# Placement of the layer-norm input statistics around the split of the transposed mixing matrix in the Vector engine's per-group schedule

A Trainium2 kernel in raw Bass, reviewed for correctness before it was run.

## The reference

~~~python
import numpy as np
import jax
import jax.numpy as jnp
def _softmax(x, axis=-1):
    return jax.nn.softmax(x, axis=axis)
def _gelu(x):
    return jax.nn.gelu(x, approximate=True)
def _silu(x):
    return jax.nn.silu(x)
def _sigmoid(x):
    return jax.nn.sigmoid(x)
def _layernorm(x, axis=-1, eps=1e-05):
    m = jnp.mean(x, axis=axis, keepdims=True)
    v = jnp.var(x, axis=axis, keepdims=True)
    return (x - m) / jnp.sqrt(v + eps)
def _scatter_add(tgt, idx, src, axis=0):
    return tgt.at[idx].add(src)
def _segment_sum(src, seg, n):
    return jax.ops.segment_sum(src, seg, n)
kernel_name = 'mk_adj_preln_d2_adj_r2_777e24'
def setup_inputs(seed: int=0):
    np.random.seed(seed)
    _w = jnp.asarray
    def _rec_inputs():
        import jax
        import jax.numpy as jnp
        _gk = jax.random.key(seed)
        x = 7.22e-05 + 1 * jax.random.normal(jax.random.fold_in(_gk, 1), (128, 128, 512), jnp.float32)
        _w = (1.0 + jnp.arange(128, dtype=jnp.float32)) ** (-0.5)
        _w = _w / _w.mean()
        _pij = jnp.clip(0.125 * _w[:, None] * _w[None, :], 0.0, 1.0)
        _a = jax.random.uniform(jax.random.fold_in(_gk, 2), (128, 128)) < _pij
        _a = jnp.logical_or(_a, jnp.eye(128, dtype=bool))
        _af = _a.astype(jnp.float32)
        adj = _af
        return (x, adj)
    x, adj = _rec_inputs()
    def _L0_gnn_setup():
        import jax, jax.numpy as jnp
        import numpy as np
        EPS = 1e-08
        def _row_stochastic_causal(A, causal_mask):
            A = A * causal_mask
            deg = jnp.maximum(A.sum(axis=-1, keepdims=True), EPS)
            return A / deg
        key = jax.random.key(seed)
        k = jax.random.split(key, 5)
        B, N, D = (4, 1024, 512)
        s = 1.0 / np.sqrt(D)
        h = jax.random.normal(k[0], (B, N, D), dtype=jnp.float32)
        W_lang = jax.random.normal(k[1], (D, D), dtype=jnp.float32) * s
        W_grav = jax.random.normal(k[2], (D, D), dtype=jnp.float32) * s
        W_V = jax.random.normal(k[3], (D, D), dtype=jnp.float32) * s
        W_O = jax.random.normal(k[4], (D, D), dtype=jnp.float32) * s
        causal_mask = jnp.tril(jnp.ones((N, N), dtype=jnp.float32))
        gate_logit = jnp.zeros((), jnp.float32)
        log_sigma = jnp.zeros((), jnp.float32)
        return {'h': h, 'causal_mask': causal_mask, 'W_lang': W_lang, 'W_grav': W_grav, 'W_V': W_V, 'W_O': W_O, 'gate_logit': gate_logit, 'log_sigma': log_sigma}
    _L0_gnn_all = _L0_gnn_setup()
    _L0_gnn_in = {k: v for k, v in _L0_gnn_all.items() if k in ('W_lang', 'W_grav', 'W_V', 'W_O', 'gate_logit', 'log_sigma')}
    del _L0_gnn_all
    def _L1_gnn_setup():
        import jax, jax.numpy as jnp
        import numpy as np
        DIM = 199
        K_HOP = 3
        def _khop_support(n, k):
            A = np.eye(n, dtype=np.float64)
            idx = np.arange(n)
            A[idx, (idx + 1) % n] = 1.0
            A[(idx + 1) % n, idx] = 1.0
            S = np.linalg.matrix_power(A, k)
            return (S > 0).astype(np.float32)
        key = jax.random.key(seed)
        kx, kk = jax.random.split(key)
        batch, n, f = (128, DIM, 512)
        x = jax.random.normal(kx, (batch, n, f), dtype=jnp.float32)
        support = jnp.asarray(_khop_support(n, K_HOP))
        limit = float(np.sqrt(6.0 / (n + n)))
        kernel = jax.random.uniform(kk, (n, n), minval=-limit, maxval=limit, dtype=jnp.float32)
        bias = jnp.zeros((f,), dtype=jnp.float32)
        return {'x': x, 'support': support, 'kernel': kernel, 'bias': bias}
    _L1_gnn_all = _L1_gnn_setup()
    _L1_gnn_in = {k: v for k, v in _L1_gnn_all.items() if k in ('bias',)}
    del _L1_gnn_all
    return {'x': x, 'adj': adj, 'L0_gnn_W_lang': _L0_gnn_in['W_lang'], 'L0_gnn_W_grav': _L0_gnn_in['W_grav'], 'L0_gnn_W_V': _L0_gnn_in['W_V'], 'L0_gnn_W_O': _L0_gnn_in['W_O'], 'L0_gnn_gate_logit': _L0_gnn_in['gate_logit'], 'L0_gnn_log_sigma': _L0_gnn_in['log_sigma'], 'L1_gnn_bias': _L1_gnn_in['bias']}
def reference(x, adj, L0_gnn_W_lang, L0_gnn_W_grav, L0_gnn_W_V, L0_gnn_W_O, L0_gnn_gate_logit, L0_gnn_log_sigma, L1_gnn_bias):
    import jax
    import jax.numpy as jnp
    def _L0_gnn_ref(h, causal_mask, W_lang, W_grav, W_V, W_O, gate_logit, log_sigma):
        import jax, jax.numpy as jnp
        import numpy as np
        EPS = 1e-08
        def _row_stochastic_causal(A, causal_mask):
            A = A * causal_mask
            deg = jnp.maximum(A.sum(axis=-1, keepdims=True), EPS)
            return A / deg
        z_l = jnp.einsum('bnd,ed->bne', h, W_lang)
        z_g = jnp.einsum('bnd,ed->bne', h, W_grav)
        v = jnp.einsum('bnd,ed->bne', h, W_V)
        N = h.shape[-2]
        not_eye = 1.0 - jnp.eye(N, dtype=h.dtype)
        zn = z_l / jnp.maximum(jnp.linalg.norm(z_l, axis=-1, keepdims=True), EPS)
        A_l = jnp.maximum(jnp.einsum('bnd,bmd->bnm', zn, zn), 0.0) * not_eye
        sq = jnp.sum(z_g * z_g, axis=-1, keepdims=True)
        d2 = jnp.maximum(sq + jnp.swapaxes(sq, -1, -2) - 2.0 * jnp.einsum('bnd,bmd->bnm', z_g, z_g), 0.0)
        sigma = jnp.exp(log_sigma)
        A_g = jnp.exp(-d2 / (2.0 * sigma * sigma)) * not_eye
        K_l = _row_stochastic_causal(A_l, causal_mask)
        K_g = _row_stochastic_causal(A_g, causal_mask)
        w_l = jax.nn.sigmoid(gate_logit)
        K = w_l * K_l + (1.0 - w_l) * K_g
        out = jnp.einsum('bnm,bmd->bnd', K, v)
        return jnp.einsum('bnd,ed->bne', out, W_O)
    def _L1_gnn_ref(x, support, kernel, bias):
        import jax, jax.numpy as jnp
        import numpy as np
        DIM = 199
        K_HOP = 3
        def _khop_support(n, k):
            A = np.eye(n, dtype=np.float64)
            idx = np.arange(n)
            A[idx, (idx + 1) % n] = 1.0
            A[(idx + 1) % n, idx] = 1.0
            S = np.linalg.matrix_power(A, k)
            return (S > 0).astype(np.float32)
        W = support * kernel
        out = jnp.einsum('bnf,nm->bmf', x, W)
        out = out + bias
        return out
    h = jnp.maximum(_layernorm(x, axis=-1), 0.0)
    x = x + _L0_gnn_ref(h, adj, L0_gnn_W_lang, L0_gnn_W_grav, L0_gnn_W_V, L0_gnn_W_O, L0_gnn_gate_logit, L0_gnn_log_sigma)
    h = jnp.maximum(_layernorm(x, axis=-1), 0.0)
    x = x + _L1_gnn_ref(h, adj, adj, L1_gnn_bias)
    return x
_drawn_inputs = setup_inputs
def setup_inputs(seed=0):
    import zlib
    import numpy as np
    out = dict(_drawn_inputs(seed))
    spreads = {'L1_gnn_bias': (0.0, 0.69)}
    factors = {'L0_gnn_W_lang': 8.0}
    for name, (base, spread) in spreads.items():
        noise = np.random.default_rng([zlib.crc32(name.encode()), seed]).standard_normal(out[name].shape)
        drawn = base * np.exp(spread * noise) if base else spread * noise
        out[name] = jnp.asarray(drawn.astype(out[name].dtype))
    for name, factor in factors.items():
        out[name] = (out[name] * factor).astype(out[name].dtype)
    return out
~~~

## The kernel before

This version passed the check below.

Parts that the change does not touch are left out, as marked.

~~~python
from contextlib import ExitStack
import concourse.bass as bass
from concourse import mybir
ALU = mybir.AluOpType
ACT = mybir.ActivationFunctionType
AX = mybir.AxisListType
F32 = mybir.dt.float32
F32R = mybir.dt.float32r
P = 128
GB = 4
SLOTS = 3
BANKS = 4
EPS_LN = 1e-5
EPS = 1e-8
def gnn_pair(nc, x, adj, w_lang, w_grav, w_v, w_o, gate_logit, log_sigma, bias, out):
    B, N, D = x.shape
    assert N == P and B % GB == 0 and D % P == 0 and D <= 512 and D // P == GB
    C = D // P
    NG = B // GB
    TRI = [(a, c) for a in range(C) for c in range(a + 1)]
    SUM, DIFF, SQ, DIFF4, VAR_IN, NEG_MEAN, VAR_BETWEEN, VAR, RSTD, SHIFT = range(10)
    LN_STEPS = 10
    LAST_STEPS = 7
    RN_STEPS = 2
    blk = {ac: n for n, ac in enumerate(TRI)}
    G_USES = 2 * C
    SETUP = C
    PER = G_USES + GB + 2 * GB + GB
    def first_use(i):
        return SETUP + GB + PER * i
    HI_PER = G_USES + 2 * GB
    def first_hi(i):
        return SETUP + GB + HI_PER * i + (C if not isinstance(i, int) or i else 0)
    x_g = x.rearrange("(g b) n d -> g n b d", b=GB)
    out_g = out.rearrange("(g b) n d -> g b n d", b=GB)
    with ExitStack() as ctx:
        def sb(name, shape, dt=F32):
            return ctx.enter_context(nc.sbuf_tensor(name, shape, dt))
        def sem(name):
            return ctx.enter_context(nc.semaphore(name))
# ... lines 41 to 45 left out
        MT = [sb(f"MT_{s}", [P, C, D], F32R) for s in ("hi", "lo")]
# ... lines 47 to 49 left out
        K = sb("K", [P, GB, P])
        KT = [sb(f"KT_{s}", [P, GB, P], F32R) for s in ("hi", "lo")]
# ... lines 52 to 67 left out
        bn2 = sb("bn2", [P, GB, 6])
        ln1 = sb("ln1", [P, LN_STEPS, GB])
        ln2 = sb("ln2", [P, LN_STEPS, GB])
        neg_half = sb("neg_half", [P, GB])
        quarter = sb("quarter", [P, GB])
# ... lines 73 to 89 left out
        rn_dram = nc.dram_tensor("rn_dram", [P, GB], F32).ap()
        ring = ctx.enter_context(nc.psum_tensor("ring", [P, BANKS, 512], F32))
        p_ps = ctx.enter_context(nc.psum_tensor("p_ps", [P, GB, 2, P], F32))
        r_ps = ctx.enter_context(nc.psum_tensor("r_ps", [P, GB, P], F32))
        kt_ps = ctx.enter_context(nc.psum_tensor("kt_ps", [P, GB, P], F32))
        def bank(use):
            return ring[:, use % BANKS]
        side = [p_ps[:, 0:2].rearrange("p b l m -> p (b l m)"), p_ps[:, 2:4].rearrange("p b l m -> p (b l m)"),
                r_ps[:, :, :].rearrange("p b m -> p (b m)"), kt_ps[:, :, :].rearrange("p b m -> p (b m)")]
        x_loaded, consts_loaded = sem("x_loaded"), sem("consts_loaded")
        w_loaded = {s: sem(f"w_loaded_{s}") for s in ("l0", "l1", "l2", "l3", "g", "o", "v")}
        side_hi, side_split = sem("side_hi"), sem("side_split")
# ... lines 102 to 126 left out
        h2_split = sem("h2_split")
        ln1_step, ln2_step = sem("ln1_step"), sem("ln2_step")
        h2_split_dve = sem("h2_split_dve")
        ln2_last = sem("ln2_last")
# ... lines 131 to 137 left out
        def wait_for(eng, sem, count):
            if not isinstance(count, int) or count > 0:
                eng.wait_ge(sem, count)
        block = ctx.enter_context(nc.Block())
        @block.sync
        def _(sp):
            def load_x(g):
                sp.dma_start(x_ring[:, bass.ds(g % SLOTS, 1)].rearrange("p s b d -> p (s b) d"),
                             x_g[bass.ds(g, 1)].rearrange("g n b d -> (g n) b d")).then_inc(x_loaded, 16)
            def store_out(g, use):
                for b in range(GB):
# ... lines 149 to 151 left out
            def spread_norms(g):
# ... lines 153 to 155 left out
                sp.dma_start(rn_cols[:, :, :], rn_dram.unsqueeze(0).to_broadcast([P, P, GB])).then_inc(rn_spread, 16)
            def iteration(i, load=True, store=True, after=True):
                if load:
                    sp.wait_ge(x_loaded, 16 * i + 32)
                    if store:
                        sp.wait_ge(drained, first_use(i) + G_USES + GB)
                    else:
                        sp.wait_ge(w_split, 3 * C)
                    load_x(i + 2)
                if after:
                    spread_norms(i)
                if store:
                    store_out(i - 1, first_use(i) + PER - GB * (1 if after else 2))
            w_rows = w_lang.rearrange("(c p) n -> p c n", p=P)
            for c in range(C):
# ... lines 171 to 174 left out
            sp.dma_start(raw_v, w_v.rearrange("(c p) n -> p c n", p=P)).then_inc(w_loaded["v"], 16)
            sp.wait_ge(x_loaded, 16)
            load_x(1)
            iteration(0, store=False)
# ... lines 179 to 181 left out
            iteration(NG - 2, load=False)
            iteration(NG - 1, load=False, after=False)
            store_out(NG - 1, first_use(NG))
            sp.wait_ge(out_stored, 16 * GB * NG)
        @block.gpsimd
        def _(pool):
# ... lines 188 to 197 left out
            def std_factors(g, bn, bn_done, t, step):
# ... lines 199 to 201 left out
                pool.tensor_tensor(t[:, SQ], bn[:, :, 2], bn[:, :, 5], ALU.add).then_inc(step, 1)
                pool.wait_ge(step, LN_STEPS * g + 3)
                pool.tensor_tensor(t[:, DIFF4], t[:, DIFF], quarter[:, :], ALU.mult).then_inc(step, 1)
                pool.tensor_scalar(t[:, VAR_IN], t[:, SQ], 1.0 / D, EPS_LN, ALU.mult, ALU.add).then_inc(step, 1)
                pool.tensor_scalar(t[:, NEG_MEAN], t[:, SUM], -0.5, None, ALU.mult).then_inc(step, 1)
                pool.wait_ge(step, LN_STEPS * g + 4)
                pool.tensor_tensor(t[:, VAR_BETWEEN], t[:, DIFF4], t[:, DIFF], ALU.mult).then_inc(step, 1)
                pool.wait_ge(step, LN_STEPS * g + 7)
                pool.tensor_tensor(t[:, VAR], t[:, VAR_BETWEEN], t[:, VAR_IN], ALU.add).then_inc(step, 1)
                pool.wait_ge(step, LN_STEPS * g + 8)
                pool.tensor_tensor(t[:, RSTD], t[:, VAR], neg_half[:, :], ALU.pow).then_inc(step, 1)
                pool.wait_ge(step, LN_STEPS * g + 9)
                pool.tensor_tensor(t[:, SHIFT], t[:, NEG_MEAN], t[:, RSTD], ALU.mult).then_inc(step, 1)
            def norm1(g):
                wait_for(pool, h_ready, GB * g)
                std_factors(g, bn1, bn1_done, ln1, ln1_step)
            def add_bias(g, b):
                if b == 0:
# ... lines 220 to 234 left out
            def row_norms(g, steps):
# ... lines 236 to 239 left out
                pool.tensor_tensor(wr[:, :, :], rn_lg, w8[:, :, :], ALU.mult).then_inc(rn_step, 1)
            def iteration(i, before=True, after=True):
                if after:
                    norm1(i + 1)
                if before:
                    for b in range(GB // 2):
                        add_bias(i - 1, b)
                    norm2(i - 1)
                if after:
                    diagonal(i)
                if not after:
                    row_norms(i, 3)
                if before:
                    for b in range(GB // 2, GB):
                        add_bias(i - 1, b)
                if after:
                    row_norms(i, 2)
                if before:
# ... lines 258 to 264 left out
            with pool.Fori(2, NG - 1) as i:
                iteration(i)
            iteration(NG - 1, after=False)
            g = NG - 1
            def last_factors(q):
                b0, b1 = q * GB // 2, (q + 1) * GB // 2
                pool.wait_ge(ln2_last, LAST_STEPS * (q + 1))
                pool.tensor_tensor(ln2[:, RSTD, b0:b1], ln2[:, VAR, b0:b1], neg_half[:, b0:b1], ALU.pow)\
                    .then_inc(ln2_rstd, 1)
                pool.wait_ge(ln2_rstd, 2 * q + 1)
                pool.tensor_tensor(ln2[:, SHIFT, b0:b1], ln2[:, NEG_MEAN, b0:b1], ln2[:, RSTD, b0:b1], ALU.mult)\
                    .then_inc(ln2_rstd, 1)
            last_factors(0)
# ... lines 278 to 283 left out
        def _(act):
# ... lines 285 to 288 left out
            def apply_norm1(g, wait_free=True):
                act.wait_ge(ln1_step, LN_STEPS * (g + 1))
                if wait_free:
                    act.wait_ge(t_done, GB * g)
# ... lines 293 to 296 left out
            def t_hi(g, b, n):
                act.wait_ge(t_done, GB * g + b + 1)
                act.activation(hT[0][:, :, b], bank(n).rearrange("p (c m) -> p c m", c=C), ACT.Copy)\
                   .then_inc(hi_ready, 1)
            def iteration(i, before=True, after=True):
                n = 0
                if before:
                    act.wait_ge(p_done, GB * i)
                for a in range(C):
                    for l in range(2):
                        act.wait_ge(g_done, G_USES * i + n + 1)
                        act.activation(y[0][:, a, :, l], bank(n).rearrange("p (b m) -> p b m", b=GB), ACT.Copy)\
                           .then_inc(hi_ready, 1)
                        n += 1
                        if not before and G_USES - C <= n < G_USES:
                            factor_hi(2 * (n - G_USES + C))
                            factor_hi(2 * (n - G_USES + C) + 1)
                        if before and n == 4:
                            w_g_K_g(i - 1)
                        if before and n == G_USES - 1:
                            kt_copy(i - 1)
                for c in range(C):
                    if not before:
                        act.wait_ge(setup_mm, 3 * C + c + 1)
                        act.activation(MT[0][:, c], bank(n), ACT.Copy).then_inc(hi_ready, 1)
                    n += 1
                if after:
                    apply_norm1(i + 1)
                if before:
                    act.wait_ge(s_ready, i)
                    act.wait_ge(diag_ready, i)
                for half in range(2):
                    act.wait_ge(p_done, GB * i + 2 * half + 2)
                    act.activation(P_sb[:, 2 * half:2 * half + 2], p_ps[:, 2 * half:2 * half + 2], ACT.Copy)\
                       .then_inc(p_copied, 1)
                if not after:
                    shift(i, 2)
                if before:
# ... lines 335 to 337 left out
                for b in range(GB):
                    if not after and b == 1:
                        exponentials(i)
                    act.wait_ge(v_done, GB * i + b + 1)
                    act.activation(v[0][:, b], bank(n), ACT.Copy).then_inc(hi_ready, 1)
                    n += 1
                    if after:
                        t_hi(i + 1, b, n)
                        n += 1
                    if not after and b == GB - 2:
                        w_g_K_g(i)
                    if before and b < 3:
                        for q in range(2 * b, 2 * b + 2):
                            (h2_full if b == 0 else h2_copy)(i - 1, q + 2 if b == 0 else q - 2)
                    if b == 0 and after:
                        shift(i, 1)
                if after:
                    exponentials(i)
            def h2_full(g, b, last=False):
                if last:
                    act.wait_ge(ln2_rstd, 2 * (1 + b // (GB // 2)))
                elif b == 0:
                    act.wait_ge(ln2_step, LN_STEPS * (g + 1))
                if b == 0:
                    wait_for(act, h2_split, GB * g)
# ... lines 363 to 380 left out
                for b in range(GB):
                    e = act.activation(K[:, b], A[:, b, 1], ACT.Copy, scale=deg[:, 3, b, 1:2])
                e.then_inc(tg_ready, 1)
            def kt_copy(g):
                act.wait_ge(kt_done, g + 1)
                wait_for(act, kv_done, GB * g)
                act.activation(KT[0][:, :, :], kt_ps[:, :, :], ACT.Copy).then_inc(kt_hi, 1)
            def weight_hi(parts, raw, c, loaded):
                act.wait_ge(loaded, 16)
                act.activation(parts[0][:, c], raw[:, c], ACT.Copy).then_inc(w_hi, 1)
            def factor_hi(q):
                if q < C:
                    weight_hi(wv_parts, raw_v, q, w_loaded["v"])
                else:
                    act.wait_ge(setup_mm, 2 * C + q - C + 1)
                    act.activation(woT_parts[0][:, q - C], side[q - C], ACT.Copy).then_inc(side_hi, 1)
            def lw_hi(l, banks, done):
                for c in range(C):
                    act.wait_ge(setup_mm, C * l + c + 1)
                    for a in range(c, C):
                        e = act.activation(Lw[0][:, l, blk[a, c]], banks[c][:, (a - c) * P:(a - c + 1) * P],
                                           ACT.Copy, scale=0.5 if a == c else 1.0)
                    e.then_inc(done, 1)
            for c in range(C):
                weight_hi(wl_parts, raw_l, c, w_loaded[f"l{c}"])
            for c in range(C):
                weight_hi(wg_parts, raw_g, c, w_loaded["g"])
            lw_hi(0, [bank(c) for c in range(C)], hi_ready)
            act.wait_ge(consts_loaded, 16 * 4)
            act.activation(egate, gate, ACT.Exp, scale=-1.0).then_inc(exp_gate, 1)
            act.activation(sig, lsig, ACT.Exp).then_inc(exp_gate, 1)
            apply_norm1(0, wait_free=False)
            lw_hi(1, side, side_hi)
            for b in range(GB):
                t_hi(0, b, SETUP + b)
            act.wait_ge(a2_step, 1)
            act.activation(A2[0][:, :], adj2[:, :], ACT.Copy).then_inc(a2_hi, 1)
            iteration(0, before=False)
            iteration(1)
            with act.Fori(2, NG - 1) as i:
                iteration(i)
            iteration(NG - 1, after=False)
            kt_copy(NG - 1)
            for b in range(GB):
                h2_full(NG - 1, b, last=True)
                h2_copy(NG - 1, b)
        @block.vector
        def _(dve):
            def part(t):
                return t.bitcast(F32)
            def lo(out, ps, hi, n_hi):
                dve.wait_ge(hi_ready, n_hi)
                return dve.tensor_tensor(out, ps, part(hi), ALU.subtract)
            def t_lo(b, n, n_hi):
                return lo(hT[1][:, :, b], bank(n).rearrange("p (c m) -> p c m", c=C), hT[0][:, :, b], n_hi)
            def x_stats(g):
                dve.wait_ge(x_loaded, 16 * g + 16)
                wait_for(dve, ln1_step, LN_STEPS * g)
                for b in range(GB):
                    xb = x_ring[:, bass.ds(g % SLOTS, 1), b].rearrange("p s d -> p (s d)")
                    dve.bn_stats(bn1[:, b], xb).then_inc(bn1_done, 1)
            def similarities(g, last=False):
                if last:
                    dve.wait_ge(r_done, 1)
                else:
                    dve.wait_ge(rn_spread, 16 * g + 16)
                dve.wait_ge(s_ready, g + 1)
                by_col = r_ps[:, :, :] if last else rn_cols[:, :, :].rearrange("p m b -> p b m")
                dve.tensor_tensor(A[:, :, 0], A[:, :, 0], by_col, ALU.mult).then_inc(a_ready, 1)
            maskb = mask[:, :].unsqueeze(1).to_broadcast([P, GB, P])
            def mask_l(g):
                dve.wait_ge(a_ready, 3 * g + 1)
                dve.scalar_tensor_tensor(out=A[:, :, 0], in0=A[:, :, 0], scalar=0.0, in1=maskb,
                                         op0=ALU.max, op1=ALU.mult).then_inc(a_ready, 1)
            def mask_g(g):
                dve.wait_ge(exp_done, g + 1)
                dve.scalar_tensor_tensor(out=A[:, :, 1], in0=A[:, :, 1], scalar=1.0, in1=maskb,
                                         op0=ALU.min, op1=ALU.mult).then_inc(a_ready, 1)
            def row_factors(g):
                dve.wait_ge(a_ready, 3 * g + 3)
                dve.tensor_reduce(deg[:, 0], A, AX.X, ALU.add).then_inc(deg_step, 1)
                dve.wait_ge(deg_step, 5 * g + 1)
                dve.tensor_tensor(deg[:, 1], deg[:, 0], rn_lg, ALU.mult).then_inc(deg_step, 1)
                dve.wait_ge(deg_step, 5 * g + 2)
                dve.tensor_scalar(deg[:, 1], deg[:, 1], EPS, None, ALU.max).then_inc(deg_step, 1)
                dve.wait_ge(deg_step, 5 * g + 3)
                dve.reciprocal(deg[:, 2], deg[:, 1]).then_inc(deg_step, 1)
                dve.wait_ge(deg_step, 5 * g + 4)
                dve.wait_ge(rn_step, RN_STEPS * (g + 1))
                dve.tensor_tensor(deg[:, 3], deg[:, 2], wr[:, :, :], ALU.mult).then_inc(deg_step, 1)
            def combine(g):
                dve.wait_ge(tg_ready, g + 1)
                for b in range(GB):
                    e = dve.scalar_tensor_tensor(out=K[:, b], in0=A[:, b, 0], scalar=deg[:, 3, b, 0:1],
                                                 in1=K[:, b], op0=ALU.mult, op1=ALU.add)
                e.then_inc(k_ready, 1)
            def kt_lo(g):
                dve.wait_ge(kt_hi, g + 1)
                dve.tensor_tensor(KT[1][:, :, :], kt_ps[:, :, :], part(KT[0][:, :, :]), ALU.subtract).then_inc(kt_split, 1)
            def residual(g, n, use, last=False):
                wait_for(dve, h2_done, GB * g)
                wait_for(dve, x2b_ready, GB * g)
                def add(b):
                    xb = x_ring[:, bass.ds(g % SLOTS, 1), b].rearrange("p s d -> p (s d)")
                    dve.wait_ge(kv_done, GB * g + b + 1)
                    dve.tensor_tensor(x2[:, b], bank(n + b), xb, ALU.add).then_inc(drained, 1)
                def stats(b):
                    dve.wait_ge(drained, use + b + 1)
                    dve.bn_stats(bn2[:, b], x2[:, b]).then_inc(bn2_done, 1)
                if last:
                    for b in range(GB):
                        add(b)
                        stats(b)
                        if b % 2 == 1:
                            last_factors(b - 1, b + 1, b // 2 * LAST_STEPS)
                    return
                add(0)
                for b in range(1, GB):
                    add(b)
                    stats(b - 1)
                stats(GB - 1)
            def last_factors(b0, b1, before):
                t = [ln2[:, n, b0:b1] for n in range(LN_STEPS)]
                m0, m1, q0, q1 = (bn2[:, b0:b1, n] for n in (1, 4, 2, 5))
                dve.wait_ge(ln2_step, LN_STEPS * (NG - 1))
                dve.wait_ge(h2_done, GB * (NG - 1))
                dve.wait_ge(bn2_done, GB * (NG - 1) + b1)
                dve.tensor_tensor(t[SUM], m0, m1, ALU.add).then_inc(ln2_last, 1)
                dve.tensor_tensor(t[DIFF], m0, m1, ALU.subtract).then_inc(ln2_last, 1)
                dve.tensor_tensor(t[SQ], q0, q1, ALU.add).then_inc(ln2_last, 1)
                dve.wait_ge(ln2_last, before + 2)
                dve.scalar_tensor_tensor(out=t[VAR_BETWEEN], in0=t[DIFF], scalar=0.25, in1=t[DIFF],
                                         op0=ALU.mult, op1=ALU.mult).then_inc(ln2_last, 1)
                dve.tensor_scalar(t[NEG_MEAN], t[SUM], -0.5, None, ALU.mult).then_inc(ln2_last, 1)
                dve.wait_ge(ln2_last, before + 4)
                dve.tensor_scalar(t[VAR_BETWEEN], t[VAR_BETWEEN], EPS_LN, None, ALU.add).then_inc(ln2_last, 1)
                dve.wait_ge(ln2_last, before + 6)
                dve.scalar_tensor_tensor(out=t[VAR], in0=t[SQ], scalar=1.0 / D, in1=t[VAR_BETWEEN],
                                         op0=ALU.mult, op1=ALU.add).then_inc(ln2_last, 1)
            def h2_lo(g, b):
                dve.wait_ge(h2_hi, GB * g + b + 1)
                dve.tensor_tensor(h2[1][:, b], h2f[:, b], part(h2[0][:, b]), ALU.subtract).then_inc(h2_split_dve, 1)
            def output(g, b, n):
                dve.wait_ge(l1_done, GB * g + b + 1)
                dve.wait_ge(x2b_ready, GB * g + b + 1)
                dve.tensor_tensor(x_out[:, b], bank(n), x_out[:, b], ALU.add).then_inc(drained, 1)
            def iteration(i, before=True, after=True):
                n = 0
                hi = first_hi(i)
                for a in range(C):
                    for l in range(2):
                        hi = hi + 1
                        lo(y[1][:, a, :, l], bank(n).rearrange("p (b m) -> p b m", b=GB), y[0][:, a, :, l], hi)\
                            .then_inc(drained, 1)
                        n += 1
                        if not before and G_USES - C <= n < G_USES:
                            factor_lo(2 * (n - G_USES + C))
                            factor_lo(2 * (n - G_USES + C) + 1)
                        if before and n == 1:
                            mask_g(i - 1)
                        if before and n == 2:
                            row_factors(i - 1)
                        if before and n == 4:
                            combine(i - 1)
                        if after and n == (6 if before else G_USES):
                            x_stats(i + 1)
                        if before and n == 6:
                            kt_lo(i - 1)
                if before:
                    residual(i - 1, n, first_use(i) + n)
                else:
                    for c in range(C):
                        hi += 1
                        lo(MT[1][:, c], bank(n + c), MT[0][:, c], hi).then_inc(drained, 1)
                n += GB
                if not after:
                    last_chain(i, n, hi)
                    return
                for b in range(GB):
                    hi = hi + 1
                    lo(v[1][:, b], bank(n), v[0][:, b], hi).then_inc(drained, 1)
                    n += 1
                    hi = hi + 1
                    t_lo(b, n, hi).then_inc(drained, 1 if before or b < GB - 1 else 1 + GB)
                    n += 1
                    if b == 0:
                        dve.wait_ge(diag_ready, i + 1)
                        wait_for(dve, rn_step, RN_STEPS * i)
                        wait_for(dve, p_shifted, i)
                        dve.tensor_reduce(sq[:, :, :], diag, AX.X, ALU.add).then_inc(sq_ready, 1)
                        dve.wait_ge(sq_ready, 2 * i + 1)
                        dve.tensor_scalar(sqc[:, :], sq[:, :, 0], EPS * EPS, None, ALU.max).then_inc(sq_ready, 1)
                    if b == 2:
                        sum_s(i)
                if before:
                    for b in range(GB - 1):
                        output(i - 1, b, n + b)
                similarities(i)
                if before:
                    output(i - 1, GB - 1, n + GB - 1)
                mask_l(i)
            def sum_s(g):
                dve.wait_ge(pt_done, g + 1)
                dve.tensor_tensor(A, p_ps[:, :, :, :], P_sb, ALU.add).then_inc(s_ready, 1)
            def last_chain(i, n, hi):
                select = diag_of[:, :, :].rearrange("p l m -> p (l m)").unsqueeze(1).to_broadcast([P, GB // 2, 2 * P])
                dve.wait_ge(rn_step, RN_STEPS * i)
                dve.wait_ge(p_shifted, i)
                for q in range(2):
                    half = slice(q * GB // 2, (q + 1) * GB // 2)
                    dve.wait_ge(p_copied, 2 * i + q + 1)
                    dve.tensor_tensor(diag[:, half].rearrange("p b l m -> p b (l m)"),
                                      P_sb[:, half].rearrange("p b l m -> p b (l m)"), select, ALU.mult)\
                       .then_inc(diag_ready, 1)
                    dve.wait_ge(diag_ready, i + q + 1)
                    dve.tensor_reduce(sq[:, half], diag[:, half], AX.X, ALU.add).then_inc(sq_ready, 1)
                dve.wait_ge(sq_ready, 2 * i + 2)
                dve.tensor_scalar(sqc[:, :], sq[:, :, 0], EPS * EPS, None, ALU.max).then_inc(sq_ready, 1)
                def v_lo(b):
                    lo(v[1][:, b], bank(n + b), v[0][:, b], hi + b + 1).then_inc(drained, 1)
                v_lo(0)
                sum_s(i)
                similarities(i, last=True)
                mask_l(i)
                mask_g(i)
                row_factors(i)
                for b in range(1, GB - 1):
                    v_lo(b)
                combine(i)
                v_lo(GB - 1)
                for b in range(GB):
                    output(i - 1, b, n + GB + b)
                    if b == 0:
                        kt_lo(i)
            def weight_lo(parts, raw, c, n):
                dve.wait_ge(w_hi, n)
                dve.tensor_tensor(parts[1][:, c], raw[:, c], part(parts[0][:, c]), ALU.subtract).then_inc(w_split, 1)
            def factor_lo(q):
                if q < C:
                    weight_lo(wv_parts, raw_v, q, 2 * C + q + 1)
                else:
                    dve.wait_ge(side_hi, q + 1)
                    dve.tensor_tensor(woT_parts[1][:, q - C], side[q - C], part(woT_parts[0][:, q - C]),
                                      ALU.subtract).then_inc(side_split, 1)
            def lw_lo(l, banks, hi_done, done):
                for c in range(C):
                    dve.wait_ge(hi_done, c + 1)
                    for a in range(c, C):
                        e = dve.scalar_tensor_tensor(
                            out=Lw[1][:, l, blk[a, c]], in0=banks[c][:, (a - c) * P:(a - c + 1) * P],
                            scalar=0.5 if a == c else 1.0, in1=part(Lw[0][:, l, blk[a, c]]),
                            op0=ALU.mult, op1=ALU.subtract)
                    e.then_inc(done, 1)
            for c in range(C):
                weight_lo(wl_parts, raw_l, c, c + 1)
            for c in range(C):
                weight_lo(wg_parts, raw_g, c, C + c + 1)
            x_stats(0)
            lw_lo(0, [bank(c) for c in range(C)], hi_ready, drained)
            dve.wait_ge(ident_ready, 4)
            dve.wait_ge(consts_loaded, 16 * 4)
            dve.tensor_tensor(mask[:, :], adj_sb[:, :], off_diag[:, :], ALU.mult)
            dve.tensor_tensor(adj2[:, :], adj_sb[:, :], adj_sb[:, :], ALU.mult).then_inc(a2_step, 1)
            dve.wait_ge(exp_gate, 2)
            dve.tensor_scalar(w_l, egate, 1.0, None, ALU.add).then_inc(scalars, 1)
            dve.tensor_tensor(sig2, sig, sig, ALU.mult).then_inc(scalars, 1)
            dve.wait_ge(scalars, 2)
            dve.reciprocal(w_l, w_l).then_inc(scalars, 1)
            dve.reciprocal(inv_sig2, sig2).then_inc(scalars, 1)
            dve.wait_ge(scalars, 4)
            dve.tensor_scalar(w_g, w_l, -1.0, 1.0, ALU.mult, ALU.add).then_inc(scalars, 1)
            dve.wait_ge(scalars, 5)
            for b in range(GB):
                dve.tensor_copy(w8[:, b], scal[:, 2:4]).then_inc(scalars, 1)
            lw_lo(1, side, side_hi, side_split)
            for b in range(GB):
                t_lo(b, SETUP + b, SETUP + b + 1).then_inc(drained, 1)
            dve.wait_ge(a2_hi, 1)
            dve.tensor_tensor(A2[1][:, :], adj2[:, :], part(A2[0][:, :]), ALU.subtract).then_inc(a2_step, 1)
            iteration(0, before=False)
            iteration(1)
            with dve.Fori(2, NG - 1) as i:
                iteration(i)
            iteration(NG - 1, after=False)
            g = NG - 1
            residual(g, 0, first_use(g) + PER - GB, last=True)
            h2_lo(g, 0)
            for b in range(1, GB):
                h2_lo(g, b)
                output(g, b - 1, b - 1)
            output(g, GB - 1, GB - 1)
        @block.tensor
        def _(pe):
            def free(use):
                wait_for(pe, drained, use - BANKS + 1)
            def transposes_h(g, b, n, use):
                pe.wait_ge(h_ready, GB * g + b + 1)
                free(use)
                for c in range(C):
                    mm = pe.transpose(bank(n)[:, c * P:(c + 1) * P], h[:, b, c * P:(c + 1) * P], ident[:, :])
                mm.then_inc(t_done, 1)
            def product(out, terms):
                for k, (lhsT, rhs) in enumerate(terms):
                    mm = pe.matmul(out, lhsT, rhs, start=(k == 0), stop=(k == len(terms) - 1))
                return mm
            def y_block(a, l, n, use):
                free(use)
                product(bank(n), [t for c in range(a + 1) for t in passes(
                    [w[:, l, blk[a, c]] for w in Lw],
                    [w[:, c].rearrange("p b m -> p (b m)") for w in hT])]).then_inc(g_done, 1)
            def transposes_K(g):
                pe.wait_ge(k_ready, g + 1)
                for b in range(GB):
# ... lines 694 to 698 left out
            def layer1(g, b, n, use, last=False):
                if last:
                    pe.wait_ge(h2_split_dve, b + 1)
                else:
                    pe.wait_ge(h2_split, GB * g + b + 1)
                free(use)
                product(bank(n), passes([w[:, :] for w in A2], [w[:, b] for w in h2])).then_inc(l1_done, 1)
            def transposes_rn(g):
# ... lines 707 to 709 left out
                mm.then_inc(r_done, 1)
            def iteration(i, before=True, after=True):
                n, use = 0, first_use(i)
                for a in range(C):
                    for l in range(2):
                        y_block(a, l, n, use + n)
                        n += 1
                        if before and n == G_USES - 1:
                            transposes_K(i - 1)
                        if not before and n == 1:
                            pe.wait_ge(side_split, C)
                if before:
                    pe.wait_ge(kt_split, i)
                    for b in range(GB):
                        k_v(i - 1, b, n + b, use + n + b)
                else:
                    pe.wait_ge(w_split, 3 * C)
                    pe.wait_ge(side_split, 2 * C)
# ... lines 728 to 732 left out
                n += GB
                pe.wait_ge(drained, use + G_USES)
                for b in range(GB):
                    product(p_ps[:, b].rearrange("p l m -> p (l m)"), [t for a in range(C) for t in passes(
                        [w[:, a, b] for w in hT],
                        [w[:, a, b].rearrange("p l m -> p (l m)") for w in y])]).then_inc(p_done, 1)
                if not before:
                    pe.wait_ge(drained, use + G_USES + C)
                for b in range(GB):
                    free(use + n)
                    product(bank(n), [t for c in range(C) for t in passes(
                        [w[:, c, b] for w in hT], [w[:, c] for w in MT])]).then_inc(v_done, 1)
                    n += 1
                    if b == (2 if after else 0):
                        pe.wait_ge(p_shifted, i + 1)
                        for k in range(2 * GB):
                            mm = pe.transpose(p_ps[:, k // 2, k % 2], P_sb[:, k // 2, k % 2], ident[:, :])
                        mm.then_inc(pt_done, 1)
                        if not after:
                            transposes_rn(i)
                    if after:
                        transposes_h(i + 1, b, n, use + n)
                        n += 1
                if before:
                    for b in range(GB):
                        if not after and b == GB // 2:
                            transposes_K(i)
                        layer1(i - 1, b, n + b, use + n + b)
            rows = [bank(c) for c in range(C)], side
            for l, parts in enumerate((wl_parts, wg_parts)):
                for e in range(C):
                    pe.wait_ge(w_split, C * l + e + 1)
                    for c in range(C):
                        for k, (lhsT, rhs) in enumerate(passes([w[:, e, c * P:(c + 1) * P] for w in parts],
                                                               [w[:, e, c * P:D] for w in parts])):
                            mm = pe.matmul(rows[l][c][:, 0:D - c * P], lhsT, rhs,
                                           start=(e == 0 and k == 0), stop=(e == C - 1 and k == 2))
                        if e == C - 1:
                            mm.then_inc(setup_mm, 1)
# ... lines 772 to 784 left out
            with pe.Fori(2, NG - 1) as i:
                iteration(i)
            iteration(NG - 1, after=False)
            g = NG - 1
            use = first_use(g) + PER - GB
# ... lines 790 to 794 left out
_INS = ["x", "adj", "L0_gnn_W_lang", "L0_gnn_W_grav", "L0_gnn_W_V", "L0_gnn_W_O",
        "L0_gnn_gate_logit", "L0_gnn_log_sigma", "L1_gnn_bias"]
def kernel(**inputs):
# ... lines 798 to 802 left out
    for name in _INS:
# ... lines 804 to 807 left out
        args.append(nc.dram_tensor(f"in_{name}", a.shape, mybir.dt.from_np(a.dtype), kind="ExternalInput").ap())
    out = nc.dram_tensor("out", arrays["in_x"].shape, F32, kind="ExternalOutput").ap()
# ... lines 810 to 813 left out
~~~

## The change

The Vector engine's steady-state iteration computes four `bn_stats` for the next group and then the low part of the transposed mixing matrix `KT`, which TensorE needs before `k_v`. The change gives `x_stats` a range of batch items. Two statistics now run before `kt_lo(i - 1)`, covering the time until `kt_hi` arrives, and two run after it, so TensorE gets `KT` sooner. The first and last iterations and the setup keep their old order.

~~~diff
--- before.py
+++ after.py
@@ -432,12 +432,13 @@
                 dve.wait_ge(hi_ready, n_hi)
                 return dve.tensor_tensor(out, ps, part(hi), ALU.subtract)
             def t_lo(b, n, n_hi):
                 return lo(hT[1][:, :, b], bank(n).rearrange("p (c m) -> p c m", c=C), hT[0][:, :, b], n_hi)
-            def x_stats(g):
-                dve.wait_ge(x_loaded, 16 * g + 16)
-                wait_for(dve, ln1_step, LN_STEPS * g)
-                for b in range(GB):
+            def x_stats(g, b0, b1):
+                if b0 == 0:
+                    dve.wait_ge(x_loaded, 16 * g + 16)
+                    wait_for(dve, ln1_step, LN_STEPS * g)
+                for b in range(b0, b1):
                     xb = x_ring[:, bass.ds(g % SLOTS, 1), b].rearrange("p s d -> p (s d)")
                     dve.bn_stats(bn1[:, b], xb).then_inc(bn1_done, 1)
             def similarities(g, last=False):
                 if last:
@@ -541,12 +542,17 @@
                         if before and n == 2:
                             row_factors(i - 1)
                         if before and n == 4:
                             combine(i - 1)
-                        if after and n == (6 if before else G_USES):
-                            x_stats(i + 1)
-                        if before and n == 6:
-                            kt_lo(i - 1)
+                        if n == G_USES - 2:
+                            if before and after:
+                                x_stats(i + 1, 0, GB // 2)
+                            if before:
+                                kt_lo(i - 1)
+                            if before and after:
+                                x_stats(i + 1, GB // 2, GB)
+                        if not before and n == G_USES:
+                            x_stats(i + 1, 0, GB)
                 if before:
                     residual(i - 1, n, first_use(i) + n)
                 else:
                     for c in range(C):
@@ -634,9 +640,9 @@
             for c in range(C):
                 weight_lo(wl_parts, raw_l, c, c + 1)
             for c in range(C):
                 weight_lo(wg_parts, raw_g, c, C + c + 1)
-            x_stats(0)
+            x_stats(0, 0, GB)
             lw_lo(0, [bank(c) for c in range(C)], hi_ready, drained)
             dve.wait_ge(ident_ready, 4)
             dve.wait_ge(consts_loaded, 16 * 4)
             dve.tensor_tensor(mask[:, :], adj_sb[:, :], off_diag[:, :], ALU.mult)
~~~

## The check

The check is the build for the chip, then a run in the instruction-level simulator with its race detector on. The run must end, and the outputs must be finite and agree with the reference within bounds. The ways it can end:

A. it passes
B. a data race: two accesses to the same memory (SBUF, PSUM or DRAM) that nothing orders, a PSUM bank conflict among them
C. a semaphore race: a wait that different increments can meet, or an increment or clear that is not ordered with a wait and can change what the wait sees
D. deadlock or hang: instructions wait on each other for ever, whether the build finds the cycle, the simulator stops, or the run times out
E. NaN or inf turns up in an output or on the way
F. wrong values: finite, but they differ from the reference by more than the check allows
G. a read of memory that was never written or still holds another tile's data, or an access out of bounds
H. the build refuses the kernel: no space, an operand or instruction that the hardware rules do not allow, or a check of the builder such as low-precision accumulation
I. the chip stops the program with an error

## The review, before the run

The Vector engine's work is the same set of instructions. In iterations with `before and after`, `kt_lo(i - 1)` moves ahead of the last two `bn_stats` of group i+1. With C = 4, `G_USES - 2` is 6, the old position.

**Deadlock (highest risk).** The last two `bn1_done` increments now sit behind `dve.wait_ge(kt_hi, g + 1)`. A cycle would need `kt_hi` for group i-1 to depend on the statistics of group i+1.
- ACT issues `kt_copy(i - 1)` at `n == G_USES - 1`, before `apply_norm1(i + 1)`, the first ACT step that needs those statistics.
- PE issues `transposes_K(i - 1)` after seven `y_block` calls and before any `transposes_h(i + 1, ...)`. The seventh block (index 6) needs `drained` at use+6-3 = use+3. The Vector engine has drained six blocks by then.
- `k_ready` comes from `combine(i - 1)` at n == 4. That needs `tg_ready` and, through `row_factors`, `rn_step` at 2i. Pool produces the latter in its iteration i-1.
- Pool's iteration i opens with `norm1(i + 1)` and blocks on all four statistics. Everything it does afterwards (`add_bias(i - 1)`, `norm2(i - 1)`, `diagonal(i)`, `row_norms(i, 2)`, `h2_lo(i - 1, b)`) is consumed after `kt_lo(i - 1)` in every stream.

No cycle exists. The waits on `x_loaded` and `ln1_step` still precede `kt_lo`, as before.

**Counts.**
- `bn1_done` still gains 2 + 2 = 4 per group. Setup covers group 0 with `x_stats(0, 0, GB)`, iteration 0 covers group 1, iteration 1 covers group 2, and the loop over 2..30 covers groups 3..31. Iteration 31 (`after=False`) issues none. The total is 32 × 4.
- `kt_split` gains one per group. `if before: kt_lo(i - 1)` still runs in iterations 1..31, and `last_chain` does group 31. PE's `pe.wait_ge(kt_split, i)` matches.
- `if not before and n == G_USES` drops the test of `after`, but the only `before=False` call is iteration 0, where `after` is true.
- Neither `drained` nor `hi_ready` is touched.

**`bn1` reuse.** The half with `b0 == 0` waits `ln1_step` at 10·g before overwriting. The second half follows it in the same Vector stream, so Pool's reads of the previous group are finished for items 2 and 3 too. Pool's readiness count for the new group still totals four per group.

**`x_ring`.** The `x_loaded` wait at 16·g+16 in the first half covers the whole four-item load. Loads are serialised by `sp.wait_ge(x_loaded, 16 * i + 32)`, so no partial increments mix. The second half reads slot (i+1)%3. The next load, `load_x(i + 2)`, writes (i+2)%3. The next write to this slot is `load_x(i + 4)`, gated on a `drained` count from iteration i+2.

**`KT` and `kt_ps`.** `kt_lo` follows ACT's read through `kt_hi`, so the two engines do not share the bank at once. ACT's `wait_for(act, kv_done, GB * g)` protects both `KT` parts from the previous `k_v`. PE's next write to `kt_ps` waits on `k_ready` from a `combine` that follows this `kt_lo`.

**Lost implied ordering.** `kt_split` used to imply that all four statistics were done, and no longer does. The consumers of the statistics use `bn1_done`. Recycling of `x_ring` uses a `drained` value reached after `residual(i - 1)`, behind both halves. Nothing relied on the lost implication.

**Shapes and numerics.** Each `bn_stats` has the same operands and `g % SLOTS` slice, and `b` is still a Python integer. `kt_lo` shares no bytes with the statistics, so no value changes and no unwritten memory is read. All callers use the new signature.

The least trusted place is the second `x_stats` call behind `kt_lo`, since Pool's whole iteration starts on it. The trace above closes it; the effect is only timing.

Chances: A 95%, B 1%, C 1%, D 1.5%, E 0.2%, F 0.5%, G 0.3%, H 0.4%, I 0.1%.

Forecast: A.

## The result

The version passed the check.

## Why

Below, i is the trip number. With C = 4, `G_USES` is 8, so `G_USES - 2` is 6, the place where both steps stood before. Trips 1 to 30 now run two `bn_stats`, `kt_lo(i - 1)`, then two `bn_stats`. The old kernel passed with all four first.

**The wait now in front of the second half.** In Vector's code, `combine(i - 1)` stands at n == 4, `kt_lo(i - 1)` at n == 6, and the second `x_stats` call right after it. `kt_lo` waits on `kt_hi`.
- ACT raises `kt_hi` in `kt_copy(i - 1)` at `n == G_USES - 1`, before `apply_norm1(i + 1)`.
- `kt_copy` needs `kt_done`. PE runs `transposes_K(i - 1)` after seven `y_block` calls; the seventh needs `drained` at use + 6 - 3 = use + 3, and Vector has given use + 6.
- `transposes_K` needs `k_ready`, already issued by `combine`. `combine` rests on `rn_step` at 2i, which Pool raises in its trip i - 1.

Nothing in this chain needs the statistics of group i + 1.

Two misplacements would have broken it (not run).
- `kt_lo(i - 1)` ahead of `combine(i - 1)` would wait for a `KT` made from a `K` not yet combined.
- The second half behind the first `lo(v[1][:, b], ...)` would also hang. That step needs `hi_ready` from ACT's copy of v, which stands after `apply_norm1(i + 1)`. That in turn waits `ln1_step` at 10·(i + 2), which Pool builds from the missing statistics.

**Counts.** `kt_lo` stays under `if before:` alone, so trips 1 to 31 raise `kt_split` 31 times and `last_chain` adds the 32nd. Under `before and after`, trip 31 would have skipped it: `kt_split` would stop at 30 against `pe.wait_ge(kt_split, i)` at 31. Vector would then stall in `residual` on `kv_done`, and the run would hang (not run).

`bn1_done` gains four per group: setup, trip 0, trip 1 and trips 2 to 30 cover 32 groups.

**The guard only at `b0 == 0`.** The two waits, `x_loaded` at 16·g + 16 and `ln1_step` at 10·g, run before either half in one in-order Vector stream. The second half starts later, so both waits cover it. Calling the half with `b0 = 2` first would have put it ahead of the `x_loaded` wait (not run). Pool's reads of `bn1` would still have been ordered: the first `lo` of trip i waits `hi_ready` from an ACT copy that stands after `apply_norm1(i)`, which waits `ln1_step` at 10·(i + 1).

**`x_ring`.** `load_x(i + 2)` writes slot (i + 2) mod 3, while both halves read (i + 1) mod 3. The next load into that slot is `load_x(i + 4)`, behind a `drained` count from trip i + 2.

**`KT` and `kt_ps`.** `kt_copy` waits `kv_done` at 4·(i - 1), so the previous `k_v` has finished with both parts before `kt_hi` rises and `kt_lo` writes `KT[1]`. The next write to `kt_ps` waits on a `combine` that stands after this `kt_lo`.

**Not settled.** Pool's wait on `bn1_done` lies in left-out lines; the pass is consistent with a count of four per group. The result shows no timing, so whether TensorE gets `KT` sooner is open.

## On a chip

The result gives no time, so any gain on a chip is open. The Trainium skill's "VectorE: DVE Perf Modes" warns that program order alone does not make a Vector read after a Vector write safe; by the code, the new neighbours `bn_stats` and `kt_lo` share no bytes, so the change adds no such pair. No chip run is shown.

## The review in hindsight

The forecast was right. The deciding step was following `kt_hi` back through `kt_copy`, `transposes_K` and `combine` to Pool's trip i - 1, which shows that the statistics now behind `kt_lo` are not needed to raise it. The counts for `bn1_done` and `kt_split`, trip 31 included, closed the other way to hang, and the paragraph on lost implied ordering asked what `kt_split` had promised before.

One statement is wider than the printed lines: that what Pool does after `norm1(i + 1)` "is consumed after `kt_lo(i - 1)` in every stream". Parts of Pool's and ACT's iterations are left out. The visible waits support it and the pass agrees with it.

## What to carry to other kernels

When a step that waits on other engines is moved ahead of work on an in-order engine, follow its semaphore back to the root and check that nothing on the way needs the work now behind it. When a guarded loop is split into ranges, check that the range holding the waits runs first in the same stream. Then count the moved increments for the first and last trips separately, because that is where the conditions differ. Ask also what the old order implied to those who wait on the moved semaphore.
